# Building the transposed source one-hots directly from a DRAM-staged row list of in-block numbers, instead of one-hots that TensorE transposes per pair

A Trainium2 kernel in raw Bass, reviewed for correctness before it was run.

## The reference

~~~python
import numpy as np
import jax
import jax.numpy as jnp
def _softmax(x, axis=-1):
    return jax.nn.softmax(x, axis=axis)
def _gelu(x):
    return jax.nn.gelu(x, approximate=True)
def _silu(x):
    return jax.nn.silu(x)
def _sigmoid(x):
    return jax.nn.sigmoid(x)
def _layernorm(x, axis=-1, eps=1e-05):
    m = jnp.mean(x, axis=axis, keepdims=True)
    v = jnp.var(x, axis=axis, keepdims=True)
    return (x - m) / jnp.sqrt(v + eps)
def _scatter_add(tgt, idx, src, axis=0):
    return tgt.at[idx].add(src)
def _segment_sum(src, seg, n):
    return jax.ops.segment_sum(src, seg, n)
kernel_name = 'mk_gnn_resnorm_d1_gnn_r8_3e2c7a'
def setup_inputs(seed: int=0):
    np.random.seed(seed)
    _w = jnp.asarray
    def _rec_inputs():
        import jax
        import jax.numpy as jnp
        _gk = jax.random.key(seed)
        x = -0.000202 + 1 * jax.random.normal(jax.random.fold_in(_gk, 1), (12500, 128), jnp.float32)
        _s = jax.random.randint(jax.random.fold_in(_gk, 2), (200000,), 0, 12500, jnp.int32)
        _d = jax.random.randint(jax.random.fold_in(_gk, 3), (200000,), 0, 12500, jnp.int32)
        _loop = jnp.arange(12500, dtype=jnp.int32)
        src = jnp.concatenate([_s, _d, _loop])
        dst = jnp.concatenate([_d, _s, _loop])
        _o = jnp.argsort(dst, stable=True)
        src = src[_o]
        dst = dst[_o]
        return (x, src, dst)
    x, src, dst = _rec_inputs()
    def _L0_gnn_setup():
        import jax, jax.numpy as jnp
        import numpy as np
        N_NODES = 6250
        N_EDGES = 100000
        DIM = 128
        ATTN_DIM = 64
        key = jax.random.key(seed)
        ks = jax.random.split(key, 8)
        X = jax.random.normal(ks[0], (N_NODES, DIM), dtype=jnp.float32)
        edge_index = jax.random.randint(ks[1], (2, N_EDGES), 0, N_NODES, dtype=jnp.int64)
        s = 1.0 / np.sqrt(DIM)
        sa = 1.0 / np.sqrt(ATTN_DIM)
        Wq = jax.random.uniform(ks[2], (DIM, ATTN_DIM), jnp.float32, -s, s)
        Wk = jax.random.uniform(ks[3], (DIM, ATTN_DIM), jnp.float32, -s, s)
        Wphi = jax.random.uniform(ks[4], (ATTN_DIM,), jnp.float32, -sa, sa)
        Wy_w = jax.random.uniform(ks[5], (DIM, DIM), jnp.float32, -s, s)
        Wy_b = jax.random.uniform(ks[6], (DIM,), jnp.float32, -s, s)
        We = jax.random.uniform(ks[7], (ATTN_DIM, DIM), jnp.float32, -sa, sa)
        return {'X': X, 'edge_index': edge_index, 'Wq': Wq, 'Wk': Wk, 'Wphi': Wphi, 'Wy_w': Wy_w, 'Wy_b': Wy_b, 'We': We}
    _L0_gnn_all = _L0_gnn_setup()
    _L0_gnn_in = {k: v for k, v in _L0_gnn_all.items() if k in ('Wq', 'Wk', 'Wphi', 'Wy_w', 'Wy_b', 'We')}
    del _L0_gnn_all
    return {'x': x, 'src': src, 'dst': dst, 'L0_gnn_Wq': _L0_gnn_in['Wq'], 'L0_gnn_Wk': _L0_gnn_in['Wk'], 'L0_gnn_Wphi': _L0_gnn_in['Wphi'], 'L0_gnn_Wy_w': _L0_gnn_in['Wy_w'], 'L0_gnn_Wy_b': _L0_gnn_in['Wy_b'], 'L0_gnn_We': _L0_gnn_in['We']}
def reference(x, src, dst, L0_gnn_Wq, L0_gnn_Wk, L0_gnn_Wphi, L0_gnn_Wy_w, L0_gnn_Wy_b, L0_gnn_We):
    import jax
    import jax.numpy as jnp
    def _L0_gnn_ref(X, edge_index, Wq, Wk, Wphi, Wy_w, Wy_b, We):
        import jax, jax.numpy as jnp
        import numpy as np
        N_NODES = 6250
        N_EDGES = 100000
        DIM = 128
        ATTN_DIM = 64
        N = X.shape[0]
        src, dst = (edge_index[0], edge_index[1])
        q = (X @ Wq)[src]
        k = (X @ Wk)[dst]
        e = jnp.tanh(q + k)
        scores = e @ Wphi
        scores = scores - jnp.max(scores)
        exp_scores = jnp.exp(scores)
        denom = jax.ops.segment_sum(exp_scores, src, num_segments=N)
        alpha = exp_scores / (denom[src] + 1e-09)
        vy = (X @ Wy_w + Wy_b)[dst]
        ve = e @ We
        msg = alpha[:, None] * (vy + ve)
        out = jax.ops.segment_sum(msg, src, num_segments=N)
        return out
    edge_index = jnp.stack([src, dst])
    x = _layernorm(x + _L0_gnn_ref(x, edge_index, L0_gnn_Wq, L0_gnn_Wk, L0_gnn_Wphi, L0_gnn_Wy_w, L0_gnn_Wy_b, L0_gnn_We), axis=-1)
    return x
_drawn_inputs = setup_inputs
def setup_inputs(seed=0):
    import zlib
    import numpy as np
    out = dict(_drawn_inputs(seed))
    spreads = {}
    factors = {}
    for name, (base, spread) in spreads.items():
        noise = np.random.default_rng([zlib.crc32(name.encode()), seed]).standard_normal(out[name].shape)
        drawn = base * np.exp(spread * noise) if base else spread * noise
        out[name] = jnp.asarray(drawn.astype(out[name].dtype))
    for name, factor in factors.items():
        out[name] = (out[name] * factor).astype(out[name].dtype)
    return out
~~~

## The kernel before

This version passed the check below.

Parts that the change does not touch are left out, as marked.

~~~python
import concourse.bass as bass
from concourse import mybir
from contextlib import ExitStack
PARTS = 128
COLS = 64
UNIT = 4
PAIR = 2
UNITS_PER_PAIR = PAIR * PARTS // UNIT
UNITS_PER_ROW = COLS // UNIT
UNITS_PER_TILE = PARTS // UNIT
CHUNK = 16
PAIRS_PER_CHUNK = CHUNK // PAIR
LOOSE_BOUND = 30.0
FAR = 65536.0
SKIP = float(1 << 21)
ENGINES = ("sync", "gpsimd", "vector", "scalar", "tensor")
class Line:
    def __init__(self, engine, sem):
        self.engine, self.sem, self.n = engine, sem, 0
    def after(self):
        if self.n:
            self.engine.wait_ge(self.sem, self.n)
# ... lines 23 to 25 left out
def gnn_program(nc, x, src, dst, Wq, Wk, Wphi, Wy_w, Wy_b, We, out):
    f32, i32, u32 = mybir.dt.float32, mybir.dt.int32, mybir.dt.uint32
    bf16, f16 = mybir.dt.bfloat16, mybir.dt.float16
    ALU, ACT, AX = mybir.AluOpType, mybir.ActivationFunctionType, mybir.AxisListType
    N, D = x.shape
    E = src.shape[0]
    A = Wq.shape[1]
    NB = -(-N // PARTS)
    LAST = N - (NB - 1) * PARTS
    NT = -(-E // PARTS)
    EW = E // PARTS
    EREST = E - EW * PARTS
    ROW = A + D
    SUMS = D + A + 1
    SLOT = ROW + A + 1
    TPG = min(NT, PARTS * COLS // PARTS, (PARTS * COLS - NB * (UNIT - 1)) // PARTS)
    NG = -(-NT // TPG)
    g_tiles = [min(TPG, NT - g * TPG) for g in range(NG)]
    max_units = (E + NG * NB * (UNIT - 1)) // UNIT
    max_pairs = (max_units + NB * (UNITS_PER_PAIR - 1)) // UNITS_PER_PAIR
    NP = -(-max_pairs // PAIRS_PER_CHUNK) * PAIRS_PER_CHUNK
    NTS = NP * PAIR
    LU = NTS * UNITS_PER_TILE
    MAPC = 16
    assert NP <= PARTS * MAPC and N + 1 < 1 << 14 and NB * (UNIT - 1) < PARTS * COLS // 2
    NBL = 8
    NBH = -(-NB // NBL)
    assert TPG * NBL <= 512
    PB = 512 // NB
    GB = 4
    NE = NB + 1
    UPG = PARTS * UNITS_PER_ROW
    NQ = -(-NB // GB)
    XR = 4
    TX = 4
    MANY = 1 << 20
    NHC = -(-TPG // CHUNK)
    UNIT_BITS, UPP_BITS = UNIT.bit_length() - 1, UNITS_PER_PAIR.bit_length() - 1
    assert UNIT == 1 << UNIT_BITS and UNITS_PER_PAIR == 1 << UPP_BITS
    table = nc.dram_tensor("table", (N + 1, ROW), f32).ap()
    slist = nc.dram_tensor("sorted_list", (LU, UNIT), i32).ap()
    ctx = ExitStack()
    def sb(where, name, shape, dt):
        return where.enter_context(nc.sbuf_tensor(name, shape, dt))
    def sem(name):
        return ctx.enter_context(nc.semaphore(name))
    with ctx:
        bank = [ctx.enter_context(nc.psum_tensor(f"bank{i}", [PARTS, 512], f32)) for i in range(8)]
        row1 = sb(ctx, "row_1_to_128", [PARTS, PARTS], f32)
        part = sb(ctx, "partition_number", [PARTS, 1], f32)
        row1c = sb(ctx, "row_1_to_128_chunk", [PARTS, PARTS, CHUNK], bf16)
        identf = sb(ctx, "identity_f32", [PARTS, PARTS], f32)
        identb = sb(ctx, "identity_bf16", [PARTS, PARTS], bf16)
        before = sb(ctx, "before", [PARTS, PARTS], bf16)
        before_far = sb(ctx, "before_far", [PARTS, PARTS], bf16)
# ... lines 81 to 87 left out
        BOUND, NSHIFT, RMAX, GMAX, EPS9, TMP = (stat[:, i:i + 1] for i in range(6))
        passes = sb(ctx, "passes", [1, 1], i32)
        used = sb(ctx, "pairs_used", [1, 1], i32)
        q3 = sb(ctx, "q_parts", [PARTS, NB * 3 * A], bf16)
        bmap = sb(ctx, "pair_blocks", [PARTS, 2, MAPC], i32)
        q3v = q3[:, :].rearrange("p (b s f) -> p b s f", s=3, f=A)
        fences = {k: sem(f"fence_{k}") for k in ENGINES}
        def fence(e, name, n):
            e.drain().then_inc(fences[name], 1)
            for other in ENGINES:
                if other != name:
                    e.wait_ge(fences[other], n)
        def spread(col, n, m):
            return col.rearrange("p (a m) -> p a m", a=1).to_broadcast([PARTS, n, m])
        sort, early = ExitStack(), ExitStack()
# ... lines 103 to 120 left out
        ZU = max(z for z in range(1, 65) if LU // PARTS % z == 0)
# ... lines 122 to 136 left out
        COUNT, TURNED = [bank[4], bank[5]], [bank[6], bank[7]]
        GPS = -(-NG // (NQ + XR + 2))
        STEPS = max(-(-(NG + 3) // GPS), NQ + XR + 2)
# ... lines 140 to 147 left out
        def sync_early(e):
# ... lines 149 to 157 left out
            e.dma_start(web[A:A + 1, :], Wy_b.rearrange("(a n) -> a n", a=1)).then_inc(weights_loaded, 16)
            e.dma_start(phi[:, :], Wphi.rearrange("(a n) -> a n", a=1).to_broadcast([PARTS, A])).then_inc(weights_loaded, 16)
            e.wait_ge(row0_made, 1)
            e.dma_start(table[0:1, :], row0[:, :]).then_inc(row0_stored, 16)
# ... lines 162 to 176 left out
        def gpsimd_early(e):
            e.iota(row1[:, :], [[1, PARTS]], base=1, channel_multiplier=0, allow_small_or_imprecise_dtypes=True).then_inc(iotas_made, 1)
            e.iota(part[:, :], [[0, 1]], base=1, channel_multiplier=1, allow_small_or_imprecise_dtypes=True).then_inc(iotas_made, 1)
            e.iota(row1c[:, :, :], [[1, PARTS], [0, CHUNK]], base=1, channel_multiplier=0,
                   allow_small_or_imprecise_dtypes=True).then_inc(iotas_made, 1)
# ... lines 182 to 186 left out
        ALL_EDGES = 16 * (4 if EREST else 2)
        def vector_early(e, line):
# ... lines 189 to 202 left out
            line.after()
            e.tensor_scalar(passes[:, :], BOUND[0:1, :], LOOSE_BOUND, 1.0, ALU.is_ge, ALU.add).then_inc(consts_made, 1)
            line.did(e.memset(row0[:, :], 0.0))
            line.after()
            line.did(e.tensor_scalar(row0[:, 0:A], phi[0:1, :], 0.0, 60.0, ALU.is_lt, ALU.mult))
            line.after()
            e.tensor_scalar(row0[:, 0:A], row0[:, 0:A], -30.0, None, ALU.add).then_inc(row0_made, 1)
            S_, D_ = srcs[:, :], dsts[:, :]
            e.wait_ge(edges_loaded, ALL_EDGES)
# ... lines 212 to 226 left out
            e.wait_ge(rec_hi_int, 1)
            e.tensor_scalar(D_, D_, 2047, None, ALU.bitwise_and).then_inc(rec_lo_int, 1)
            if g_tiles[-1] < TPG:
                line.did(e.memset(counts[:, NG - 1, :], 0.0))
            for i in range(STEPS):
# ... lines 232 to 248 left out
                for g in groups_of(i, 0):
# ... lines 250 to 257 left out
                    e.tensor_tensor(hotl[:, g % 3, :, 0:T], spread(blk_lo[:, a:a + T], NBL, T), rowt[:, 0:NBL, 0:T],
                                    ALU.is_equal).then_inc(hots_made, 1)
        def scalar_early(e):
            def table_x(i):
                r0, r1 = N * i // TX, N * (i + 1) // TX
                e.dma_start(table[1 + r0:1 + r1, A:ROW], x[r0:r1, :]).then_inc(table_x_stored, 16)
            e.wait_ge(block_int, 1)
            e.activation(blk[:, :], tmp, ACT.Copy).then_inc(block_made, 1)
            e.wait_ge(high_int, 1)
            e.activation(blk_hi[:, :], high, ACT.Copy).then_inc(high_made, 1)
            e.wait_ge(edges_loaded, ALL_EDGES)
            e.activation(dsts[:, :], dsts[:, :], ACT.Copy, scale=256.0, bias=257.0).then_inc(dst_scaled, 1)
            e.wait_ge(rec_hi_int, 1)
            e.activation(rec_hi[:, :], tmp, ACT.Copy)
# ... lines 272 to 274 left out
            for i in range(STEPS):
                k = i - (XR - 1)
                if 0 <= k < NQ:
                    n = q_split(k)[1]
                    e.wait_ge(x_turned, k + 1)
                    if k >= 2:
                        e.wait_ge(kq_made, k - 1)
                    e.activation(xT[:, k % 2, 0:n * PARTS], bank[k % 2][:, 0:n * PARTS], ACT.Copy).then_inc(xT_made, 1)
                k = i - XR
                if 0 <= k < NQ:
# ... lines 285 to 287 left out
                    if k >= XR:
                        e.wait_ge(k_stored[k % XR], x_loads(k - XR))
                        e.wait_ge(rest_made, k - XR + 1)
                        e.wait_ge(q0_made, k - XR + 1)
                    e.activation(kst[:, k % XR, 0:n, :], kq, ACT.Copy).then_inc(kst_made, 1)
                    e.wait_ge(kst_made, k + 1)
                    for w0, w, r in [(0, whole, PARTS)] * (whole > 0) + [(whole, 1, LAST)] * (whole < n):
                        r0 = 1 + (b0 + w0) * PARTS
                        e.dma_start(table[r0:r0 + (w - 1) * PARTS + r, 0:A].rearrange("(b p) f -> p b f", p=r),
                                    kst[0:r, k % XR, w0:w0 + w, 0:A]).then_inc(k_stored[k % XR], 16)
                    e.activation(q3v[:, b0:b0 + n, 0, :], kst[:, k % XR, 0:n, A:2 * A], ACT.Copy).then_inc(q0_made, 1)
                k = i - (XR + 1)
                if 0 <= k < NQ:
                    b0, n, _ = q_split(k)
                    e.wait_ge(rest_made, k + 1)
                    e.activation(q3v[:, b0:b0 + n, 1, :], rest[:, k % 2, 0:n, :], ACT.Copy).then_inc(q1_made, 1)
                for j in range(i * GPS, (i + 1) * GPS):
                    g = j - 3
                    if 0 <= g < NG:
                        T = g_tiles[g]
# ... lines 308 to 310 left out
                        e.activation(counts[0:T, g, :].rearrange("t (h l) -> t h l", l=NBL),
                                     TURNED[g % 2][0:T, 0:NBL * NBH].rearrange("t (l h) -> t h l", h=NBH), ACT.Copy).then_inc(counts_out, 1)
                    g = j - 1
                    if 0 <= g < NG:
                        T = g_tiles[g]
                        e.wait_ge(tiles_counted, g + 1)
                        if g >= 2:
                            e.wait_ge(counts_turned, g - 1)
                        e.activation(tiles_of[:, g % 2, 0:T * NBL], COUNT[g % 2][0:NBH, 0:T * NBL], ACT.Copy).then_inc(tiles_out, 1)
                if 1 <= i <= TX:
                    table_x(i - 1)
                if i == 0:
                    e.wait_ge(zeros_made, 1)
                    e.dma_start(slist.rearrange("(p r a) u -> p r (a u)", p=PARTS, a=ZU),
                                spread(zeros[:, :], LU // PARTS // ZU, ZU * UNIT)).then_inc(list_zeroed, 16)
            for i in range(STEPS, TX + 1):
                table_x(i - 1)
            e.wait_ge(list_zeroed, 16)
        def tensor_early(e):
            e.wait_ge(consts_made, 1)
            for i in range(STEPS):
# ... lines 332 to 352 left out
                for j in range(i * GPS, (i + 1) * GPS):
                    g = j - 3
                    if 0 <= g < NG:
                        T = g_tiles[g]
# ... lines 357 to 364 left out
                    if 0 <= g < NG:
                        T, C = g_tiles[g], COUNT[g % 2]
# ... lines 367 to 395 left out
        TOTS, BASES = [bank[6], bank[0]], [bank[7], bank[1]]
        COLB, TOT, BASE = bank[4], bank[6], bank[7]
        GH = 512 // (2 * UNITS_PER_ROW)
        DEST = bank[0:4]
# ... lines 400 to 405 left out
        PLANS = [(n, g0, min(PB, NG - g0)) for n, g0 in enumerate(range(0, NG, PB))]
        cstart, cunit, cupto, cdelta, cstep = (colf[:, i, :] for i in range(5))
        def v3(ap, m):
            return ap[:, 0:m * NB].rearrange("p (g b) -> p g b", b=NB)
        def gpsimd_plan(e):
# ... lines 411 to 414 left out
        def scalar_plan(e):
            for n, g0, m in PLANS:
                k = n % 2
                e.wait_ge(totals_sum, n + 1)
                if n >= 2:
                    e.wait_ge(starts_made, n - 1)
                    e.wait_ge(units_out, n - 1)
                e.activation(toti[:, k, 0:m, :], v3(TOTS[k], m), ACT.Copy, bias=float(UNIT - 1)).then_inc(totals_out, 1)
                e.wait_ge(units_int, n + 1)
                e.activation(units[:, g0:g0 + m, :], toti[:, k, 0:m, :], ACT.Copy).then_inc(units_out, 1)
                e.wait_ge(base_split, n + 1)
                e.activation(base[0:TPG, :, g0:g0 + m, :], basei[0:TPG, k, 1:3, 0:m, :], ACT.Copy).then_inc(base_out, 1)
        def tensor_plan(e):
            for n, g0, m in PLANS:
# ... lines 429 to 455 left out
        def vector_plan(e, line):
            e.memset(starts[:, :, 0:1], 0.0).then_inc(starts_zeroed, 1)
            e.wait_ge(starts_zeroed, 1)
            for n, g0, m in PLANS:
# ... lines 460 to 470 left out
                e.scalar_tensor_tensor(basei[0:TPG, k, 0, 0:m, :], starts[0:TPG, g0:g0 + m, 0:NB], float(UNIT), v3(BASES[k][0:TPG, :], m),
                                       ALU.mult, ALU.add).then_inc(base_int_made, 1)
                e.wait_ge(base_int_made, n + 1)
                e.tensor_scalar(basei[0:TPG, k, 1, 0:m, :], basei[0:TPG, k, 0, 0:m, :], -PARTS, None, ALU.bitwise_and)
                e.tensor_scalar(basei[0:TPG, k, 2, 0:m, :], basei[0:TPG, k, 0, 0:m, :], PARTS - 1, None, ALU.bitwise_and).then_inc(base_split, 1)
            e.wait_ge(cols_turned, 1)
            line.did(e.tensor_copy(cstart[0:NE], COLB[0:NE, 0:NG]))
# ... lines 478 to 558 left out
        PLV, PLA = [bank[0], bank[1], bank[2], bank[7]], [bank[3], bank[4]]
        OUTP = [bank[5], bank[6]]
# ... lines 561 to 569 left out
        def batches(g, c):
            T = min(g_tiles[g], (c + 1) * CHUNK)
# ... lines 572 to 611 left out
        def vector_sort(e, line):
# ... lines 613 to 618 left out
            for what, g, c in sort_steps():
# ... lines 620 to 624 left out
                if what == "records":
# ... lines 626 to 628 left out
                    e.tensor_tensor(hotc[:, k, :, 0:m], spread(pcol[:, g % 2, cols], COLS, m), row1c[:, 0:COLS, 0:m],
                                    ALU.is_equal).then_inc(cols_made, 1)
                    e.tensor_tensor(hotr[:, k, :, 0:m], spread(prow[:, g % 2, cols], PARTS, m), row1c[:, :, 0:m], ALU.is_equal)
                    e.wait_ge(cols_made, n + 1)
# ... lines 633 to 643 left out
                elif what == "hot":
                    if g >= 2:
                        e.wait_ge(placed_for_vector, vector_batches_to(g - 2, c))
                    e.tensor_tensor(hot[:, g % 2, c, :, 0:m], spread(blk[:, a:a + m], NB, m), rowbc[:, :, 0:m], ALU.is_equal).then_inc(hots_ready, 1)
                elif what == "merge":
                    e.wait_ge(high_out, g + 1)
                    e.tensor_tensor(sortd[:, g, :], shi[:, :], OUTP[g % 2][:, COLS:2 * COLS], ALU.add).then_inc(group_merged, 1)
                elif what == "split":
                    T = g_tiles[g]
# ... lines 653 to 660 left out
                    line.did(e.tensor_scalar(prow[:, g % 2, 0:T], prc[:, 0, 0:T], 1.0, None, ALU.add))
                    e.tensor_scalar(pcol[:, g % 2, 0:T], prc[:, 1, 0:T], 1.0, None, ALU.add).then_inc(places_split, 1)
        def scalar_sort(e):
            e.wait_ge(near_made, 1)
            for what, g, c in sort_steps():
# ... lines 666 to 689 left out
                elif what == "add" and c == chunks_in(g) - 1:
                    e.wait_ge(records_added, n + 1)
                    if g >= 1:
                        e.wait_ge(group_merged, g)
                    e.activation(shi[:, :], OUTP[g % 2][:, 0:COLS], ACT.Copy, scale=2048.0).then_inc(high_out, 1)
        def tensor_sort(e):
            for what, g, c in sort_steps():
                n = chunk_no(g, c)
                k = n % 2
                if what == "place":
                    for t0, mt, by_scalar in batches(g, c):
                        if by_scalar:
                            b = scalar_batch[g, t0]
                            P = PLA[b % 2]
                            if b >= 2:
                                e.wait_ge(relus_done, relu_ends[b - 2][1])
                        else:
                            b = vector_batch[g, t0]
                            P = PLV[b % 4]
                            if b >= 4:
                                e.wait_ge(places_reduced, b - 3)
                        for t in range(t0, t0 + mt):
# ... lines 712 to 715 left out
                            e.wait_ge(hots_ready, n + 1)
                            made = e.matmul(o, before_far[:, :], hot[:, g % 2, c, :, t - c * CHUNK], start=False, stop=True)
                        made.then_inc(placed_for_scalar if by_scalar else placed_for_vector, 1)
                elif what == "add":
                    T, O = g_tiles[g], OUTP[g % 2]
                    e.wait_ge(high_records, n + 1)
                    e.wait_ge(low_records, n + 1)
                    if g >= 2:
                        e.wait_ge(group_merged, g - 1)
                    for t in range(min(CHUNK, T - c * CHUNK)):
                        made = e.matmul(O[:, 0:2 * COLS], hotr[:, k, :, t], recc[:, k, :, :, t], start=c + t == 0, stop=c * CHUNK + t == T - 1)
                    made.then_inc(records_added, 1)
        def gpsimd_sort(e):
            for g in range(NG):
                e.wait_ge(group_merged, g + 1)
                for j in range(UNITS_PER_ROW):
                    o = g * UNITS_PER_ROW + j
                    e.indirect_dma_start(slist, bass.IndirectOffsetOnAxis(ap=dest[:, o:o + 1].bitcast(u32), axis=0),
                                         sortd[:, g, j * UNIT:(j + 1) * UNIT], None, bounds_check=LU - 1, oob_is_err=False).then_inc(units_moved, 16)
            e.wait_ge(units_moved, 16 * UNITS_PER_ROW * NG)
        late.close()
        sort.close()
        main = ExitStack()
        sums = sb(main, "block_sums", [PARTS, NB * SUMS], f32)
        lists = ExitStack()
        gidx = sb(lists, "dst_rows", [PARTS, NTS], i32)
        lo = sb(lists, "src_in_block", [PARTS, NTS], bf16)
        lof = sb(lists, "src_in_block_f32", [PARTS, NTS], f32)
        score = sb(lists, "scores", [PARTS, NTS], f32)
        RING = 6
        slot = sb(lists, "gathered", [PARTS, RING, PAIR, SLOT], f32)
        oh = sb(lists, "src_onehots", [PARTS, 2, PARTS, CHUNK], bf16)
        ohT = sb(lists, "src_onehots_T", [PARTS, 3, PAIR * PARTS], bf16)
        ohw = sb(lists, "weighted_onehots", [PARTS, 3, PAIR, PARTS], f32)
        ephi = sb(lists, "e_times_phi", [PARTS, 2, PAIR, A], f32)
        wexp = sb(lists, "edge_weight", [PARTS, 4, PAIR], f32)
        rows_sb = sums[:, 0:-(-NTS // PARTS) * PARTS]
        vi = score[:, :].bitcast(i32)
        NR = -(-NTS // PARTS)
        rw, rrest = NTS // PARTS, NTS % PARTS
        half = NR // 2 * PARTS
        LB = [bank[4], bank[5], bank[6], bank[7]]
        LOADS = list(range(0, NR, 4))
        rows_cleared, list_loaded = sem("rows_cleared"), sem("list_loaded")
        rows_float_vector, rows_float_scalar = sem("rows_float_vector"), sem("rows_float_scalar")
        list_turned, list_out_vector, list_out_scalar, low_kept = sem("list_turned"), sem("list_out_vector"), sem("list_out_scalar"), sem("low_kept")
        def sync_lists(e):
            flat = slist.rearrange("(t a) u -> t (a u)", a=UNITS_PER_TILE)
            if rrest:
                e.wait_ge(rows_cleared, 1)
                e.dma_start(rows_sb[0:rrest, rw * PARTS:NR * PARTS].bitcast(i32), flat[rw * PARTS:NTS, :]).then_inc(list_loaded, 16)
            if rw:
                e.dma_start(rows_sb[:, 0:rw * PARTS].rearrange("p (k e) -> p k e", e=PARTS).bitcast(i32),
                            flat[0:rw * PARTS, :].rearrange("(k p) e -> p k e", p=PARTS)).then_inc(list_loaded, 16)
            e.wait_ge(row0_stored, 16)
        LIST_DMAS = 16 * ((rrest > 0) + (rw > 0))
        def list_width(i):
            return min(min(4, NR - i) * PARTS, NTS - i * PARTS)
        def vector_lists(e, line):
            if rrest:
                e.memset(rows_sb[:, rw * PARTS:NR * PARTS], 0.0).then_inc(rows_cleared, 1)
            e.wait_ge(list_loaded, LIST_DMAS)
            e.tensor_copy(rows_sb[:, half:], rows_sb[:, half:].bitcast(i32)).then_inc(rows_float_vector, 1)
            for n, i in enumerate(LOADS):
                if n % 2 == 0:
                    w = list_width(i)
                    e.wait_ge(list_turned, n + 1)
                    e.tensor_copy(vi[:, i * PARTS:i * PARTS + w], LB[n % 4][:, 0:w]).then_inc(list_out_vector, 1)
            e.wait_ge(list_out_vector, (len(LOADS) + 1) // 2)
            e.wait_ge(list_out_scalar, len(LOADS) // 2)
            line.did(e.tensor_scalar(gidx[:, :], vi, 8, None, ALU.logical_shift_right))
            line.after()
            e.tensor_scalar(vi, vi, 255, None, ALU.bitwise_and).then_inc(low_kept, 1)
            e.wait_ge(low_kept, 1)
            line.did(e.tensor_copy(lo[:, :], vi))
            line.did(e.memset(slot[:, :, :, SLOT - 1:SLOT], 1.0))
        def scalar_lists(e):
            e.wait_ge(list_loaded, LIST_DMAS)
            if half:
                e.activation(rows_sb[:, 0:half], rows_sb[:, 0:half].bitcast(i32), ACT.Copy).then_inc(rows_float_scalar, 1)
            for n, i in enumerate(LOADS):
                if n % 2:
                    w = list_width(i)
                    e.wait_ge(list_turned, n + 1)
                    e.activation(vi[:, i * PARTS:i * PARTS + w], LB[n % 4][:, 0:w], ACT.Copy).then_inc(list_out_scalar, 1)
            e.wait_ge(low_kept, 1)
            e.activation(lof[:, :], vi, ACT.Copy)
            e.wait_ge(table_x_stored, 16 * TX)
        def tensor_lists(e):
            e.wait_ge(rows_float_vector, 1)
            if half:
                e.wait_ge(rows_float_scalar, 1)
            for n, i in enumerate(LOADS):
                if n >= 4:
                    if n % 2:
                        e.wait_ge(list_out_scalar, n // 2 - 1)
                    else:
                        e.wait_ge(list_out_vector, n // 2 - 1)
                for j in range(min(4, NR - i)):
                    made = e.transpose(LB[n % 4][:, j * PARTS:(j + 1) * PARTS], rows_sb[:, (i + j) * PARTS:(i + j + 1) * PARTS], identf[:, :])
                made.then_inc(list_turned, 1)
        gathered = [sem(f"gathered_{i}") for i in range(RING)]
        sums_cleared_vector, sums_cleared_pool, onehots_made = sem("sums_cleared_vector"), sem("sums_cleared_pool"), sem("src_onehots_made")
        turned, turned_out, added_qk, tanh_made = sem("turned"), sem("turned_out"), sem("added_qk"), sem("tanh_made")
        times_phi, scored, weights_made, weighted = sem("times_phi"), sem("scored"), sem("weights_made"), sem("weighted")
        totalled, accumulated = sem("totalled"), sem("accumulated")
        row_max, core_max, shift_made, eps_made = sem("row_max"), sem("core_max"), sem("shift_made"), sem("eps_made")
        steps_over = {k: sem(f"steps_over_{k}") for k in ENGINES}
        arrive = {k: sem(f"pass_over_{k}") for k in ENGINES if k != "sync"}
        leave = {k: sem(f"pass_next_{k}") for k in ENGINES if k != "sync"}
        pass_sems = [*gathered, sums_cleared_vector, sums_cleared_pool, onehots_made, turned, turned_out, added_qk, tanh_made, times_phi, scored,
                     weights_made, weighted, totalled, accumulated, row_max, core_max, shift_made, eps_made, *steps_over.values()]
        QK, OT, SM = [bank[0], bank[1]], [bank[2], bank[3]], [bank[4], bank[5]]
        H3 = NB * SUMS // 3
        sure_pairs = -(-E // (PAIR * PARTS))
        NC = NP // PAIRS_PER_CHUNK
        FIRST_ASKED = min(NC, -(-sure_pairs // PAIRS_PER_CHUNK) + 1)
        TAIL = 6
        CUTS = [0, *(c * PAIRS_PER_CHUNK for c in range(FIRST_ASKED, NC + 1)), NP + TAIL]
        def block_registers(e, name):
            return [e.alloc_register(f"{name}{i}") for i in range(PAIRS_PER_CHUNK)]
        def load_blocks(e, regs, which, p):
            p_, c_ = p // MAPC, p % MAPC
            e.load(regs, bmap[p_:p_ + 1, which, c_:c_ + PAIRS_PER_CHUNK])
        def in_parts(e, part_of_pass, used_pairs, landed):
            part_of_pass(CUTS[0], CUTS[1])
            def more(i):
# ... lines 843 to 846 left out
                if i == len(CUTS) - 2:
                    part_of_pass(CUTS[i], CUTS[i + 1])
                    more(i + 1)
                    return
                with e.If(used_pairs > CUTS[i] - PAIRS_PER_CHUNK):
                    part_of_pass(CUTS[i], CUTS[i + 1])
                    more(i + 1)
                if landed:
                    with e.Else():
                        landed(CUTS[i])
            more(1)
        def gpsimd_steps(e, first, end):
            if first == 0:
                e.memset(sums[:, H3:2 * H3], 0.0).then_inc(sums_cleared_pool, 1)
            for p in range(first, min(end, NP)):
                r = p % RING
                if p >= RING:
                    e.wait_ge(totalled, p - RING + 1)
                for j in range(PAIR):
                    t = p * PAIR + j
                    e.indirect_dma_start(slot[:, r, j, 0:ROW], None, table,
                                         bass.IndirectOffsetOnAxis(ap=gidx[:, t:t + 1].bitcast(u32), axis=0)).then_inc(gathered[r], 16)
        def gpsimd_landed(e, end):
            for r in range(RING):
                uses = len(range(r, min(end, NP), RING))
                if uses:
                    e.wait_ge(gathered[r], 16 * PAIR * uses)
        def tensor_steps(e, regs, first, end):
            for step in range(first, end):
                p = step - 1
                if 0 <= p < NP:
                    c, k = p // PAIRS_PER_CHUNK, p // PAIRS_PER_CHUNK % 2
                    O = OT[p % 2][:, 0:PARTS].bitcast(bf16)
                    e.wait_ge(onehots_made, c + 1)
                    if p >= 2:
                        e.wait_ge(turned_out, p - 1)
                    for j in range(PAIR):
                        made = e.transpose(O[:, j * PARTS:(j + 1) * PARTS], oh[:, k, :, (p * PAIR + j) % CHUNK], identb[:, :])
                    made.then_inc(turned, 1)
                p = step - 2
                if 0 <= p < NP:
                    if p % PAIRS_PER_CHUNK == 0:
                        load_blocks(e, regs, 0, p)
                    K, r = QK[p % 2], p % RING
                    e.wait_ge(gathered[r], 16 * PAIR * (p // RING + 1))
                    if p >= 2:
                        e.wait_ge(tanh_made, p - 1)
                    e.matmul(K[:, 0:PAIR * A], identf[:, :], slot[:, r, :, 0:A], start=True, stop=False)
                    e.wait_ge(turned_out, p + 1)
                    for j in range(PAIR):
                        for s_ in range(3):
                            b = e.snap(regs[p % PAIRS_PER_CHUNK], min_val=0, max_val=(NB - 1) * 3 * A)
                            made = e.matmul(K[:, j * A:(j + 1) * A], ohT[:, p % 3, j * PARTS:(j + 1) * PARTS],
                                            q3[:, bass.ds(b + s_ * A, A)], start=False, stop=s_ == 2 and j == PAIR - 1)
                    made.then_inc(added_qk, 1)
                p = step - 5
                if 0 <= p < NP:
                    r = p % RING
                    e.wait_ge(weighted, p + 1)
                    if p >= 2:
                        e.wait_ge(accumulated, p - 1)
                    for j in range(PAIR):
                        made = e.matmul(SM[p % 2][:, 0:SUMS], ohw[:, p % 3, j, :], slot[:, r, j, A:SLOT], start=j == 0, stop=j == PAIR - 1)
                    made.then_inc(totalled, 1)
        def scalar_steps(e, first, end):
            for step in range(first, end):
                p = step - 1
                if 0 <= p < NP:
                    e.wait_ge(turned, p + 1)
                    if p >= 3:
                        e.wait_ge(added_qk, p - 2)
                    e.activation(ohT[:, p % 3, :], OT[p % 2][:, 0:PARTS].bitcast(bf16), ACT.Copy).then_inc(turned_out, 1)
                p = step - 2
                if 0 <= p < NP:
                    r = p % RING
                    e.wait_ge(added_qk, p + 1)
                    e.activation(slot[:, r, :, ROW:ROW + A], QK[p % 2][:, 0:PAIR * A].rearrange("p (j f) -> p j f", f=A),
                                 ACT.Tanh).then_inc(tanh_made, 1)
                p = step - 3
                if 0 <= p < NP:
                    e.wait_ge(scored, p + 1)
                    if p >= 4:
                        e.wait_ge(weighted, p - 3)
                    e.activation(wexp[:, p % 4, :], score[:, p * PAIR:(p + 1) * PAIR], ACT.Exp, bias=NSHIFT).then_inc(weights_made, 1)
        def vector_steps(e, regs, first, end):
            if first == 0:
                e.memset(sums[:, 0:H3], 0.0).then_inc(sums_cleared_vector, 1)
                e.memset(sums[:, 2 * H3:NB * SUMS], 0.0).then_inc(sums_cleared_vector, 1)
                if FIRST_ASKED < NC:
                    e.memset(score[:, (FIRST_ASKED - 1) * CHUNK:NTS], -1e30)
            for step in range(first, end):
                p = step
                if p < NP and p % PAIRS_PER_CHUNK == 0:
                    c = p // PAIRS_PER_CHUNK
                    if c >= 2:
                        e.wait_ge(turned, (c - 1) * PAIRS_PER_CHUNK)
                    e.tensor_tensor(oh[:, c % 2, :, :], spread(lo[:, c * CHUNK:(c + 1) * CHUNK], PARTS, CHUNK), row1c[:, :, :],
                                    ALU.is_equal).then_inc(onehots_made, 1)
                p = step - 3
                if 0 <= p < NP:
                    r, k = p % RING, p % 2
                    e.wait_ge(tanh_made, p + 1)
                    if p >= 2:
                        e.wait_ge(scored, p - 1)
                    e.tensor_tensor(ephi[:, k], slot[:, r, :, ROW:ROW + A], spread(phi[:, :], PAIR, A), ALU.mult).then_inc(times_phi, 1)
                    e.wait_ge(times_phi, p + 1)
                    e.tensor_reduce(score[:, p * PAIR:(p + 1) * PAIR], ephi[:, k], AX.X, ALU.add).then_inc(scored, 1)
                p = step - 6
                if 0 <= p < NP:
                    if p % PAIRS_PER_CHUNK == 0:
                        load_blocks(e, regs, 1, p)
                    b = e.snap(regs[p % PAIRS_PER_CHUNK], min_val=0, max_val=(NB - 1) * SUMS)
                    e.wait_ge(totalled, p + 1)
                    if p == 0:
                        e.wait_ge(sums_cleared_vector, 2)
                        e.wait_ge(sums_cleared_pool, 1)
                    else:
                        e.wait_ge(accumulated, p)
                    e.tensor_tensor(sums[:, bass.ds(b, SUMS)], sums[:, bass.ds(b, SUMS)], SM[p % 2][:, 0:SUMS], ALU.add).then_inc(accumulated, 1)
                p = step - 4
                if 0 <= p < NP:
                    e.wait_ge(weights_made, p + 1)
                    if p >= 3:
                        e.wait_ge(totalled, p - 2)
                    for j in range(PAIR):
                        t = p * PAIR + j
                        made = e.tensor_scalar(ohw[:, p % 3, j, :], row1[:, :], lof[:, t:t + 1], wexp[:, p % 4, j:j + 1], ALU.is_equal, ALU.mult)
# ... lines 974 to 991 left out
        FB = 2
        FX, FR = 4, 3
# ... lines 994 to 1007 left out
        TT, NUM = [bank[0], bank[1]], [bank[2], bank[3]]
        TE = A + 1
        NF = -(-NB // FB)
# ... lines 1011 to 1063 left out
        def scalar_final(e):
            for step in range(NF + 5):
                i = step - 2
                if 0 <= i < NF:
# ... lines 1068 to 1072 left out
                    e.activation(tT[:, s, 0:n, 0, :], ttv[:, :, 0, :], ACT.Copy)
                    e.activation(tT[0:TE, s, 0:n, 1, :], ttv[0:TE, :, 1, :], ACT.Copy).then_inc(sumsT_made, 1)
                i = step - 4
                if 0 <= i < NF:
# ... lines 1077 to 1082 left out
        def vector_final(e, line):
# ... lines 1084 to 1088 left out
            for step in range(NF + 5):
# ... lines 1090 to 1121 left out
                if 0 <= i < NF:
# ... lines 1123 to 1129 left out
                    made.then_inc(normed, 1)
                i = step - 4
                if 0 <= i < NF:
                    n, r = f_split(i)[1], i % FR
# ... lines 1134 to 1142 left out
        def _(e):
            sync_early(e)
            fence(e, "sync", 1)
            fence(e, "sync", 2)
            fence(e, "sync", 3)
            sync_lists(e)
            fence(e, "sync", 4)
            rounds, used_pairs = pass_count(e, "sync")
            with e.Fori(0, rounds):
                over(e, "sync")
                for s in arrive.values():
                    e.wait_ge(s, 1)
                for s in (*arrive.values(), *pass_sems):
                    e.sem_clear(s)
                for s in leave.values():
                    e.sem_inc(s, 1)
            sync_final(e)
        @block.gpsimd
        def _(e):
# ... lines 1162 to 1167 left out
            fence(e, "gpsimd", 4)
            rounds, used_pairs = pass_count(e, "gpsimd")
            with e.Fori(0, rounds):
                in_parts(e, lambda first, end: gpsimd_steps(e, first, end), used_pairs, lambda end: gpsimd_landed(e, end))
                over(e, "gpsimd")
                e.wait_ge(row_max, 1)
# ... lines 1174 to 1236 left out
_INS = ["x", "src", "dst", "L0_gnn_Wq", "L0_gnn_Wk", "L0_gnn_Wphi", "L0_gnn_Wy_w", "L0_gnn_Wy_b", "L0_gnn_We"]
def kernel(**inputs):
# ... lines 1239 to 1243 left out
    for name in _INS:
        a = np.ascontiguousarray(inputs[name])
        arrays[f"in_{name}"] = a
        args.append(nc.dram_tensor(f"in_{name}", a.shape, mybir.dt.from_np(a.dtype), kind="ExternalInput").ap())
    shape = arrays["in_x"].shape
    args.append(nc.dram_tensor("out", shape, mybir.dt.float32, kind="ExternalOutput").ap())
# ... lines 1250 to 1253 left out
~~~

## The change

The change removes the per-pair bf16 transposes on TensorE and their PSUM evacuation on ScalarE. The low byte of every sorted record is masked, converted to bf16 and stored row-wise in a DRAM scratch tensor `lolist`. SyncE then broadcasts each chunk of 16 tiles to all partitions through a ring of three buffers. VectorE makes a whole chunk of `ohT` with one `tensor_scalar` compare against the partition number.

~~~diff
--- before.py
+++ after.py
@@ -63,8 +63,9 @@
     UNIT_BITS, UPP_BITS = UNIT.bit_length() - 1, UNITS_PER_PAIR.bit_length() - 1
     assert UNIT == 1 << UNIT_BITS and UNITS_PER_PAIR == 1 << UPP_BITS
     table = nc.dram_tensor("table", (N + 1, ROW), f32).ap()
     slist = nc.dram_tensor("sorted_list", (LU, UNIT), i32).ap()
+    lolist = nc.dram_tensor("src_in_block_list", (NTS, PARTS), bf16).ap()
     ctx = ExitStack()
     def sb(where, name, shape, dt):
         return where.enter_context(nc.sbuf_tensor(name, shape, dt))
     def sem(name):
@@ -738,19 +739,22 @@
         main = ExitStack()
         sums = sb(main, "block_sums", [PARTS, NB * SUMS], f32)
         lists = ExitStack()
         gidx = sb(lists, "dst_rows", [PARTS, NTS], i32)
-        lo = sb(lists, "src_in_block", [PARTS, NTS], bf16)
         lof = sb(lists, "src_in_block_f32", [PARTS, NTS], f32)
         score = sb(lists, "scores", [PARTS, NTS], f32)
         RING = 6
         slot = sb(lists, "gathered", [PARTS, RING, PAIR, SLOT], f32)
-        oh = sb(lists, "src_onehots", [PARTS, 2, PARTS, CHUNK], bf16)
-        ohT = sb(lists, "src_onehots_T", [PARTS, 3, PAIR * PARTS], bf16)
+        LOB = 3
+        lob = sb(lists, "src_in_block_rows", [PARTS, LOB, CHUNK * PARTS], bf16)
+        ohT = sb(lists, "src_onehots_T", [PARTS, 2, CHUNK * PARTS], bf16)
         ohw = sb(lists, "weighted_onehots", [PARTS, 3, PAIR, PARTS], f32)
         ephi = sb(lists, "e_times_phi", [PARTS, 2, PAIR, A], f32)
         wexp = sb(lists, "edge_weight", [PARTS, 4, PAIR], f32)
         rows_sb = sums[:, 0:-(-NTS // PARTS) * PARTS]
+        lows_i = sums[:, -(-NTS // PARTS) * PARTS:2 * -(-NTS // PARTS) * PARTS].bitcast(i32)
+        lows_b = sums[:, 2 * -(-NTS // PARTS) * PARTS:3 * -(-NTS // PARTS) * PARTS].bitcast(bf16)
+        part0 = sb(lists, "partition_number_from_0", [PARTS, 1], f32)
         vi = score[:, :].bitcast(i32)
         NR = -(-NTS // PARTS)
         rw, rrest = NTS // PARTS, NTS % PARTS
         half = NR // 2 * PARTS
@@ -758,8 +762,9 @@
         LOADS = list(range(0, NR, 4))
         rows_cleared, list_loaded = sem("rows_cleared"), sem("list_loaded")
         rows_float_vector, rows_float_scalar = sem("rows_float_vector"), sem("rows_float_scalar")
         list_turned, list_out_vector, list_out_scalar, low_kept = sem("list_turned"), sem("list_out_vector"), sem("list_out_scalar"), sem("low_kept")
+        lows_masked, lows_made, lows_stored = sem("lows_masked"), sem("lows_made"), sem("lows_stored")
         def sync_lists(e):
             flat = slist.rearrange("(t a) u -> t (a u)", a=UNITS_PER_TILE)
             if rrest:
                 e.wait_ge(rows_cleared, 1)
@@ -767,15 +772,23 @@
             if rw:
                 e.dma_start(rows_sb[:, 0:rw * PARTS].rearrange("p (k e) -> p k e", e=PARTS).bitcast(i32),
                             flat[0:rw * PARTS, :].rearrange("(k p) e -> p k e", p=PARTS)).then_inc(list_loaded, 16)
             e.wait_ge(row0_stored, 16)
+            e.wait_ge(lows_made, 1)
+            lv = lows_b[:, 0:NR * PARTS].rearrange("p (k e) -> p k e", e=PARTS)
+            if rw:
+                e.dma_start(lolist[0:rw * PARTS, :].rearrange("(k p) e -> p k e", p=PARTS), lv[:, 0:rw, :]).then_inc(lows_stored, 16)
+            if rrest:
+                e.dma_start(lolist[rw * PARTS:NTS, :], lv[0:rrest, rw, :]).then_inc(lows_stored, 16)
+            e.wait_ge(lows_stored, LIST_DMAS)
         LIST_DMAS = 16 * ((rrest > 0) + (rw > 0))
         def list_width(i):
             return min(min(4, NR - i) * PARTS, NTS - i * PARTS)
         def vector_lists(e, line):
             if rrest:
                 e.memset(rows_sb[:, rw * PARTS:NR * PARTS], 0.0).then_inc(rows_cleared, 1)
             e.wait_ge(list_loaded, LIST_DMAS)
+            e.tensor_scalar(lows_i, rows_sb.bitcast(i32), 255, None, ALU.bitwise_and).then_inc(lows_masked, 1)
             e.tensor_copy(rows_sb[:, half:], rows_sb[:, half:].bitcast(i32)).then_inc(rows_float_vector, 1)
             for n, i in enumerate(LOADS):
                 if n % 2 == 0:
                     w = list_width(i)
@@ -786,19 +799,21 @@
             line.did(e.tensor_scalar(gidx[:, :], vi, 8, None, ALU.logical_shift_right))
             line.after()
             e.tensor_scalar(vi, vi, 255, None, ALU.bitwise_and).then_inc(low_kept, 1)
             e.wait_ge(low_kept, 1)
-            line.did(e.tensor_copy(lo[:, :], vi))
+            line.did(e.tensor_scalar(part0[:, :], part[:, :], 0.0, None, ALU.add))
             line.did(e.memset(slot[:, :, :, SLOT - 1:SLOT], 1.0))
         def scalar_lists(e):
             e.wait_ge(list_loaded, LIST_DMAS)
+            e.wait_ge(lows_masked, 1)
             if half:
                 e.activation(rows_sb[:, 0:half], rows_sb[:, 0:half].bitcast(i32), ACT.Copy).then_inc(rows_float_scalar, 1)
             for n, i in enumerate(LOADS):
                 if n % 2:
                     w = list_width(i)
                     e.wait_ge(list_turned, n + 1)
                     e.activation(vi[:, i * PARTS:i * PARTS + w], LB[n % 4][:, 0:w], ACT.Copy).then_inc(list_out_scalar, 1)
+            e.activation(lows_b[:, 0:NR * PARTS], lows_i, ACT.Copy).then_inc(lows_made, 1)
             e.wait_ge(low_kept, 1)
             e.activation(lof[:, :], vi, ACT.Copy)
             e.wait_ge(table_x_stored, 16 * TX)
         def tensor_lists(e):
@@ -815,18 +830,19 @@
                     made = e.transpose(LB[n % 4][:, j * PARTS:(j + 1) * PARTS], rows_sb[:, (i + j) * PARTS:(i + j + 1) * PARTS], identf[:, :])
                 made.then_inc(list_turned, 1)
         gathered = [sem(f"gathered_{i}") for i in range(RING)]
         sums_cleared_vector, sums_cleared_pool, onehots_made = sem("sums_cleared_vector"), sem("sums_cleared_pool"), sem("src_onehots_made")
-        turned, turned_out, added_qk, tanh_made = sem("turned"), sem("turned_out"), sem("added_qk"), sem("tanh_made")
+        lows_loaded = [sem(f"src_in_block_rows_loaded_{i}") for i in range(LOB)]
+        added_qk, tanh_made = sem("added_qk"), sem("tanh_made")
         times_phi, scored, weights_made, weighted = sem("times_phi"), sem("scored"), sem("weights_made"), sem("weighted")
         totalled, accumulated = sem("totalled"), sem("accumulated")
         row_max, core_max, shift_made, eps_made = sem("row_max"), sem("core_max"), sem("shift_made"), sem("eps_made")
         steps_over = {k: sem(f"steps_over_{k}") for k in ENGINES}
         arrive = {k: sem(f"pass_over_{k}") for k in ENGINES if k != "sync"}
         leave = {k: sem(f"pass_next_{k}") for k in ENGINES if k != "sync"}
-        pass_sems = [*gathered, sums_cleared_vector, sums_cleared_pool, onehots_made, turned, turned_out, added_qk, tanh_made, times_phi, scored,
+        pass_sems = [*gathered, sums_cleared_vector, sums_cleared_pool, onehots_made, *lows_loaded, added_qk, tanh_made, times_phi, scored,
                      weights_made, weighted, totalled, accumulated, row_max, core_max, shift_made, eps_made, *steps_over.values()]
-        QK, OT, SM = [bank[0], bank[1]], [bank[2], bank[3]], [bank[4], bank[5]]
+        QK, SM = [bank[0], bank[1]], [bank[4], bank[5]]
         H3 = NB * SUMS // 3
         sure_pairs = -(-E // (PAIR * PARTS))
         NC = NP // PAIRS_PER_CHUNK
         FIRST_ASKED = min(NC, -(-sure_pairs // PAIRS_PER_CHUNK) + 1)
@@ -854,8 +870,15 @@
                 if landed:
                     with e.Else():
                         landed(CUTS[i])
             more(1)
+        def sync_steps(e, first, end):
+            for p in range(first, min(end, NP), PAIRS_PER_CHUNK):
+                c = p // PAIRS_PER_CHUNK
+                if c >= LOB:
+                    e.wait_ge(onehots_made, c - LOB + 1)
+                e.dma_start(lob[:, c % LOB, :], lolist[c * CHUNK:(c + 1) * CHUNK, :].rearrange("(a t) e -> a (t e)", a=1)
+                            .to_broadcast([PARTS, CHUNK * PARTS])).then_inc(lows_loaded[c % LOB], 16)
         def gpsimd_steps(e, first, end):
             if first == 0:
                 e.memset(sums[:, H3:2 * H3], 0.0).then_inc(sums_cleared_pool, 1)
             for p in range(first, min(end, NP)):
@@ -872,18 +895,8 @@
                 if uses:
                     e.wait_ge(gathered[r], 16 * PAIR * uses)
         def tensor_steps(e, regs, first, end):
             for step in range(first, end):
-                p = step - 1
-                if 0 <= p < NP:
-                    c, k = p // PAIRS_PER_CHUNK, p // PAIRS_PER_CHUNK % 2
-                    O = OT[p % 2][:, 0:PARTS].bitcast(bf16)
-                    e.wait_ge(onehots_made, c + 1)
-                    if p >= 2:
-                        e.wait_ge(turned_out, p - 1)
-                    for j in range(PAIR):
-                        made = e.transpose(O[:, j * PARTS:(j + 1) * PARTS], oh[:, k, :, (p * PAIR + j) % CHUNK], identb[:, :])
-                    made.then_inc(turned, 1)
                 p = step - 2
                 if 0 <= p < NP:
                     if p % PAIRS_PER_CHUNK == 0:
                         load_blocks(e, regs, 0, p)
@@ -891,13 +904,15 @@
                     e.wait_ge(gathered[r], 16 * PAIR * (p // RING + 1))
                     if p >= 2:
                         e.wait_ge(tanh_made, p - 1)
                     e.matmul(K[:, 0:PAIR * A], identf[:, :], slot[:, r, :, 0:A], start=True, stop=False)
-                    e.wait_ge(turned_out, p + 1)
+                    c = p // PAIRS_PER_CHUNK
+                    e.wait_ge(onehots_made, c + 1)
                     for j in range(PAIR):
+                        o = (p * PAIR + j) % CHUNK * PARTS
                         for s_ in range(3):
                             b = e.snap(regs[p % PAIRS_PER_CHUNK], min_val=0, max_val=(NB - 1) * 3 * A)
-                            made = e.matmul(K[:, j * A:(j + 1) * A], ohT[:, p % 3, j * PARTS:(j + 1) * PARTS],
+                            made = e.matmul(K[:, j * A:(j + 1) * A], ohT[:, c % 2, o:o + PARTS],
                                             q3[:, bass.ds(b + s_ * A, A)], start=False, stop=s_ == 2 and j == PAIR - 1)
                     made.then_inc(added_qk, 1)
                 p = step - 5
                 if 0 <= p < NP:
@@ -909,14 +924,8 @@
                         made = e.matmul(SM[p % 2][:, 0:SUMS], ohw[:, p % 3, j, :], slot[:, r, j, A:SLOT], start=j == 0, stop=j == PAIR - 1)
                     made.then_inc(totalled, 1)
         def scalar_steps(e, first, end):
             for step in range(first, end):
-                p = step - 1
-                if 0 <= p < NP:
-                    e.wait_ge(turned, p + 1)
-                    if p >= 3:
-                        e.wait_ge(added_qk, p - 2)
-                    e.activation(ohT[:, p % 3, :], OT[p % 2][:, 0:PARTS].bitcast(bf16), ACT.Copy).then_inc(turned_out, 1)
                 p = step - 2
                 if 0 <= p < NP:
                     r = p % RING
                     e.wait_ge(added_qk, p + 1)
@@ -937,12 +946,12 @@
             for step in range(first, end):
                 p = step
                 if p < NP and p % PAIRS_PER_CHUNK == 0:
                     c = p // PAIRS_PER_CHUNK
+                    e.wait_ge(lows_loaded[c % LOB], 16 * (c // LOB + 1))
                     if c >= 2:
-                        e.wait_ge(turned, (c - 1) * PAIRS_PER_CHUNK)
-                    e.tensor_tensor(oh[:, c % 2, :, :], spread(lo[:, c * CHUNK:(c + 1) * CHUNK], PARTS, CHUNK), row1c[:, :, :],
-                                    ALU.is_equal).then_inc(onehots_made, 1)
+                        e.wait_ge(added_qk, (c - 1) * PAIRS_PER_CHUNK)
+                    e.tensor_scalar(ohT[:, c % 2, :], lob[:, c % LOB, :], part0[:, :], None, ALU.is_equal).then_inc(onehots_made, 1)
                 p = step - 3
                 if 0 <= p < NP:
                     r, k = p % RING, p % 2
                     e.wait_ge(tanh_made, p + 1)
@@ -1148,8 +1157,9 @@
             sync_lists(e)
             fence(e, "sync", 4)
             rounds, used_pairs = pass_count(e, "sync")
             with e.Fori(0, rounds):
+                in_parts(e, lambda first, end: sync_steps(e, first, end), used_pairs, None)
                 over(e, "sync")
                 for s in arrive.values():
                     e.wait_ge(s, 1)
                 for s in (*arrive.values(), *pass_sems):
~~~

## The check

The check is the build for the chip, then a run in the instruction-level simulator with its race detector on. The run must end, and the outputs must be finite and agree with the reference within bounds. The ways it can end:

A. it passes
B. a data race: two accesses to the same memory (SBUF, PSUM or DRAM) that nothing orders, a PSUM bank conflict among them
C. a semaphore race: a wait that different increments can meet, or an increment or clear that is not ordered with a wait and can change what the wait sees
D. deadlock or hang: instructions wait on each other for ever, whether the build finds the cycle, the simulator stops, or the run times out
E. NaN or inf turns up in an output or on the way
F. wrong values: finite, but they differ from the reference by more than the check allows
G. a read of memory that was never written or still holds another tile's data, or an access out of bounds
H. the build refuses the kernel: no space, an operand or instruction that the hardware rules do not allow, or a check of the builder such as low-precision accumulation
I. the chip stops the program with an error

## The review, before the run

Sizes used: N=12500, E=412500, NB=98, NP=1768, NTS=3536, NC=221, NR=28, rw=27, rrest=80, half=1792, LOB=3.

**`rows_sb` in the list phase (least trust).** VectorE now runs `e.tensor_scalar(lows_i, rows_sb.bitcast(i32), 255, ...)`, which reads all 3584 columns of `rows_sb`. The next VectorE instruction is `e.tensor_copy(rows_sb[:, half:], rows_sb[:, half:].bitcast(i32))`, which overwrites columns 1792 to 3583 of what the mask reads.

ScalarE guards its half with `e.wait_ge(lows_masked, 1)`. VectorE has no such wait, so only program order separates the read from the overwrite.

Elsewhere the kernel guards this shape on its own engine:
- `gidx` is taken from `vi`, then `line.after()` comes before `vi` is masked in place.
- `e.wait_ge(rec_hi_int, 1)` comes before `D_` is masked.
- `scored, p - 1` comes before `ephi` is reused.
- `q0_made` comes before `kst` is reused.

Some of those waits are redundant, so they do not prove that the detector asks for them. A detector that orders accesses only through completion semaphores reports this pair. On silicon the copy would most likely start after the mask has read its input, so values alone would not show it.

**`lows_i` and `lows_b`.** They occupy `sums` columns 3584–7167 and 7168–10751, within 18914. ScalarE waits for `lows_masked`, and SyncE waits for `lows_made`. The stores are counted by `lows_stored` to 32, which is both DMAs, before fence 4. The memsets of `sums` come after that fence. Safe.

**Uninitialised bytes.** The last block's partitions 80–127 are cleared under `rows_cleared`. `lolist` rows 0–3455 and 3456–3535 are all written. Safe.

**Layout.** `lolist[k*128+p, e]` is the low byte of tile `k*128+p`, edge `e`. `lob[:, c % LOB, t*128+e]` repeats it on every partition. `part` is an iota with base 1, so `part0` is p+1 despite its name. That matches the old comparison with `row1c`, which runs from 1. Padding has value 0 and matches nothing. `o = (p * PAIR + j) % CHUNK * PARTS` picks the right tile. Values up to 128 are exact in bf16.

**`lob` ring.** DMA c waits for `onehots_made` ≥ c-2, so chunk c-3 has been consumed. Each `lows_loaded` semaphore has one DMA in flight, and VectorE waits for `16 * (c // LOB + 1)`. Safe.

**`ohT`.** Chunk c overwrites chunk c-2. `e.wait_ge(added_qk, (c - 1) * PAIRS_PER_CHUNK)` covers that chunk's last pair, and TensorE waits for `onehots_made` c+1. Safe.

**Progress.** VectorE step 8c needs pairs up to 8c-9 added. Those need gathers released by pairs up to 8c-15, whose weights were made by VectorE step 8c-11. There is no cycle. SyncE waits only for `onehots_made`.

**Pass end.** `sync_steps` and `vector_steps` cover the same chunks in each part (0–1624, then steps of 8). VectorE waits for every load before it arrives, so the clears of `lows_loaded` are ordered and `landed=None` is enough.

**Space.** Removed 16800 bytes, added 20484. The visible tensors come to about 199.5 KB per partition. The Trainium skill's SBUF page gives about 208 KiB usable. The context tensors not shown should fit, though they cannot be counted.

**Operands.** The bitwise mask uses int32 on both sides. `tensor_scalar` takes an fp32 `[P,1]` scalar with bf16 data. The broadcast DMA follows the `Wphi` pattern. Semaphores grow by about four.

Chances: A 0.40, B 0.48, C 0.02, D 0.02, E 0.01, F 0.02, G 0.01, H 0.04, I 0.00.

Forecast: B

## The result

The version failed with a data race.

~~~text
RaceCondition: Single-core race (core 0)
WRITE(block_sums) without proper synchronization with prior op READ(block_sums) which is DVE instruction #2174, but this WRITE is only synchronized with DVE instructions through #2173.
Prior Instruction I-20955 : DVE TensorScalarPtr wait:S[list_loaded]>=32 out=[dt.int32@block_sums_set+3584:[[18914, 128], [1, 3584]]] in=[dt.int32@block_sums_set:[[18914, 128], [1, 3584]], 255] op0=AluOpType.bitwise_and reverse0=False op1=AluOpType.bypass reverse1=False apply_transpose=False is_tensor_scalar_addr=False is_scalar_tensor_tensor=False is_tensor_tensor_scan=False negate_second_output=False  update:S[lows_masked]++1
Current Instruction I-20956 : DVE TensorCopy out=[dt.float32@block_sums_set+1792:[[18914, 128], [1, 1792]]] in=[dt.int32@block_sums_set+1792:[[18914, 128], [1, 1792]]]  update:S[rows_float_vector]++1
~~~

## The repair

A later version passed the same check. Against the failing version:

~~~diff
--- before.py
+++ after.py
@@ -782,18 +782,19 @@
             e.wait_ge(lows_stored, LIST_DMAS)
         LIST_DMAS = 16 * ((rrest > 0) + (rw > 0))
         def list_width(i):
             return min(min(4, NR - i) * PARTS, NTS - i * PARTS)
         def vector_lists(e, line):
             if rrest:
                 e.memset(rows_sb[:, rw * PARTS:NR * PARTS], 0.0).then_inc(rows_cleared, 1)
             e.wait_ge(list_loaded, LIST_DMAS)
             e.tensor_scalar(lows_i, rows_sb.bitcast(i32), 255, None, ALU.bitwise_and).then_inc(lows_masked, 1)
+            e.wait_ge(lows_masked, 1)
             e.tensor_copy(rows_sb[:, half:], rows_sb[:, half:].bitcast(i32)).then_inc(rows_float_vector, 1)
             for n, i in enumerate(LOADS):
                 if n % 2 == 0:
                     w = list_width(i)
                     e.wait_ge(list_turned, n + 1)
                     e.tensor_copy(vi[:, i * PARTS:i * PARTS + w], LB[n % 4][:, 0:w]).then_inc(list_out_vector, 1)
             e.wait_ge(list_out_vector, (len(LOADS) + 1) // 2)
             e.wait_ge(list_out_scalar, len(LOADS) // 2)
             line.did(e.tensor_scalar(gidx[:, :], vi, 8, None, ALU.logical_shift_right))
~~~

## Why

The fault lies in two adjacent VectorE instructions in `vector_lists`. The change added the first: `e.tensor_scalar(lows_i, rows_sb.bitcast(i32), 255, None, ALU.bitwise_and).then_inc(lows_masked, 1)`. It reads all of `rows_sb`, which is NR × PARTS = 28 × 128 = 3584 columns at the start of `block_sums`.

The next instruction was already there: `e.tensor_copy(rows_sb[:, half:], rows_sb[:, half:].bitcast(i32))`. It converts in place, so it writes columns 1792 to 3583, the upper half of what the mask reads. The pair is a write after a read on one engine, with no wait between the two.

The message prints these operands. I-20955 is the mask: its input is `block_sums_set` at offset 0 with 3584 columns, and its output is at `+3584`. I-20956 is the copy: its output is at `+1792` with 1792 columns. The memory is called `block_sums` because `rows_sb` and `lows_i` are both slices of `sums`.

The tool says that the write "is only synchronized with DVE instructions through #2173", while the read is #2174. The only wait between the memset and the copy is `e.wait_ge(list_loaded, LIST_DMAS)`, and the message shows it on the mask.

That limit fits the code. The memset before the mask increments `rows_cleared`. SyncE waits for that before the DMA of the last rows, and VectorE waits for the DMA, so the memset is known to be complete. Nothing says the same of the mask. That #2173 is this memset is inferred from the order of the code, since the message does not name it.

In the version before the change, no instruction of VectorE read `rows_sb` ahead of the copy, so there was no read on that engine to order the copy after. The change guarded only one of the two engines that convert `rows_sb` in place. ScalarE got `e.wait_ge(lows_masked, 1)` before it converts columns 0 to 1791. That wait orders ScalarE after the mask and does nothing for VectorE's own copy.

The repair adds one line between the two instructions: `e.wait_ge(lows_masked, 1)` on VectorE. The mask itself raises `lows_masked` to 1 on completion, so the copy cannot start until the mask has finished reading. This is a cure, because the read and the write are now ordered by a completion. The count is right: `lows_masked` is incremented once, outside the pass loop, and both waiters ask for 1.

The wait cannot block for ever, because the increment belongs to an earlier instruction of the same queue, and that instruction depends only on `list_loaded`.

The shown difference holds nothing else. The `lolist` staging, the `lob` ring, the new `ohT` and SyncE's part in the pass loop stand unchanged in the version that passed, so none of them caused this failure.

The message reports this one race and shows nothing about values. Whether the data would have come out right without the wait is not settled.

## On a chip

Harm on a chip is not shown. The Trainium skill's VectorE page says that the pipeline flush between Vector operations is no data-visibility fence and reports stale results for read-after-write pairs on one engine. It measures no write-after-read pair like this one, so nothing shown settles whether the copy could overtake the mask's reads.

## The review in hindsight

The review was right, and it named the exact pair under its least-trusted place. The deciding step was to set the mask's full range beside the columns the next instruction overwrites, and then to see that "ScalarE guards its half with `e.wait_ge(lows_masked, 1)`. VectorE has no such wait, so only program order separates the read from the overwrite." The comparison with `line.after()` between `gidx` and the in-place mask of `vi` showed the same shape guarded on the same engine.

One sentence goes further than its support: "On silicon the copy would most likely start after the mask has read its input". The VectorE page has the next operation wait for the pipeline flush, but adds that one that is not held starts earlier, and no measurement shown covers a write after a read. The 0.40 left on A came from doubt over whether the detector credits program order on one engine; the message answers that it does not for this pair.

## What to carry to other kernels

When a new reader is put in front of an in-place update, list every engine that later overwrites the range, the reader's own engine included, and see that each is ordered after the reader's completion, by a wait or, on the reader's own engine, by a wait or an explicit drain. Program order on VectorE did not count as ordering for the detector here, even between two adjacent instructions. Check slices by column numbers on the underlying tensor, since several names may alias one allocation.
